# A change to a kernel

A Trainium2 kernel in raw Bass. Each change is traced through the code before it is run; then its result is given, and at the end why.

## The kernel

This version passes the check below. Parts that the changes do not touch are left out, as marked.

~~~python
from contextlib import ExitStack
import concourse.bass as bass
from concourse import mybir
from concourse.alu_op_type import AluOpType as ALU
ACT = mybir.ActivationFunctionType
AX = mybir.AxisListType
F32 = mybir.dt.float32
I32 = mybir.dt.int32
BF16 = mybir.dt.bfloat16
P = 128
C = 64
J = 4
F = J * C
TG = 8
GE = TG * P
SLOTS = 4
BANKS = 4
CH = 2
STRIP = P // BANKS
NEAR = 24
REACH = 88
# ... lines 22 to 30 left out
    def __init__(self, nodes, edges):
        self.nodes = nodes
        self.edges = edges
        self.tiles = -(-(nodes + REACH) // (2 * P))
        self.half = self.tiles * P
        self.chunks = -(-self.tiles // CH)
        self.rows = 2 * self.half
        self.groups = SLOTS * (-(-edges // (GE * SLOTS)))
        self.edge_tiles = self.groups * TG
        self.padded_edges = self.groups * GE
        self.full_tiles = -(-edges // P)
        self.dump = self.rows
        self.sum_rows = self.rows + P
        self.rounds = self.groups // SLOTS
        self.early = self.tiles - LATE
        self.hand_tiles = self.rounds // TURN
        self.node_from = self.rounds - self.early
# ... lines 48 to 52 left out
    def __init__(self, misfit, misfit_made, patterns, copied, up_out, sz):
        self.misfit, self.misfit_made = misfit, misfit_made
        self.patterns, self.copied, self.up_out = patterns, copied, up_out
        self.tiles, self.chunks = sz.tiles, sz.chunks
        self.counts = {}
# ... lines 58 to 71 left out
def at_least(engine, semaphore, value):
    if isinstance(value, int) and value <= 0:
        return
    engine.wait_ge(semaphore, value)
# ... lines 76 to 108 left out
    last = count // 2 - 2
# ... lines 110 to 117 left out
def slot_of(i, u, ahead=0):
    return i + (u + ahead) // SLOTS, (u + ahead) % SLOTS
def build(nc, x_cm, edges_in, hand_in, dst_pt, dst_rows, first_dst, rbf_in, w_up_dram, table_dram, out, sz):
    G = sz.groups
    with ExitStack() as top:
        def sem(name):
            return top.enter_context(nc.semaphore(name))
        def keep(name, shape, dt=F32):
            return top.enter_context(nc.sbuf_tensor(name, shape, dt))
# ... lines 127 to 129 left out
        fold_halves = keep("fold_halves", [P, P])
        x = keep("x", [P, sz.tiles, J, P])
        sums = keep("sums", [P, 2, sz.rows])
        table = keep("table", [P, WEIGHT_COLUMNS])
        at = 0
        parts = {}
# ... lines 136 to 139 left out
        eps_col = keep("eps_col", [P, 1])
# ... lines 141 to 144 left out
        base_i = keep("base_i", [P, G], I32)
# ... lines 146 to 157 left out
        with ExitStack() as ctx:
            def sb(name, shape, dt=F32):
                return ctx.enter_context(nc.sbuf_tensor(name, shape, dt))
# ... lines 161 to 175 left out
            up_ps = [[ctx.enter_context(nc.psum_tensor(f"up_ps{s}_{q}", [P, J, 2, C], F32))
# ... lines 177 to 233 left out
            def _(dve):
# ... lines 235 to 292 left out
                nc.vector.tensor_scalar(strip_at[:, :], strip_at[:, :], strip_lane[:, 0:1], None,
                                        ALU.add).then_inc(dve_step, 1)
                dve.wait_ge(table_in, 16)
                for h in range(2):
                    dots = w_m4[:, h * F + 2 * C:h * F + 3 * C]
                    nc.vector.tensor_scalar(dots, dots, float(3.0 ** -0.5), None, ALU.mult).then_inc(dve_step, 1)
                dve.wait_ge(dve_step, 12 + 2 * (BANKS - 1))
# ... lines 300 to 302 left out
            def _(pe):
                pe.wait_ge(w_up_in, 16)
                def project(k):
# ... lines 306 to 309 left out
                    for q, t in enumerate(chunks[k]):
                        for j in range(J):
                            last = nc.tensor.matmul(up_ps[s][q][:, j, :, :], x[:, t, j, :],
                                                    w_up[:, min(j, 1), :], start=True, stop=True)
                        last.then_inc(up_done, 1)
                for k in range(len(chunks)):
                    project(k)
# ... lines 317 to 332 stand in the diff
    def tiles_of(g, b):
        return min(2, max(0, full(g) - first_tile(b)))
    w_m1, w_m2, w_m3, w_m4 = parts["w_m1"], parts["w_m2"], parts["w_m3"], parts["w_m4"]
    with ExitStack() as ctx:
        def sb(name, shape, dt=F32):
            return ctx.enter_context(nc.sbuf_tensor("near_" + name, shape, dt))
        def ps(name, shape):
            return ctx.enter_context(nc.psum_tensor("near_" + name, shape, F32))
        def sem(name):
            return ctx.enter_context(nc.semaphore("near_" + name))
        X = [sb(f"X{s}", [P, TG + (s == SLOTS - 1), F]) for s in range(SLOTS)]
        hand_idx = sb("hand_idx", [1, P], I32)
        hid = sb("hid", [P, 4 * P])
        node.b.append(hid[:, :].rearrange("p (j n) -> p j n", j=J))
        hid3 = [sb(f"hid3_{s}", [P, 4 * P]) for s in range(2)]
        prod = [sb(f"prod{s}", [P, TG, 8, C]) for s in range(2)]
        hot = [sb(f"hot{s}", [P, TG, 4, NEAR]) for s in range(2)]
        strips = [sb(f"strips{s}", [P, F]) for s in range(2)]
        shift = [sb(f"shift{s}", [P, REACH]) for s in range(2)]
# ... lines 352 to 360 stand in the diff
        mark_ps = ps("mark_ps", [P, 512])
        lanes = mark_ps[:, 0:REACH]
        marks = mark_ps[:, P:P + TG * NEAR].rearrange("p (t w) -> p t w", t=TG)
        acc = mark_ps[:, 3 * P:4 * P]
        gathered = [sem(f"gathered{s}") for s in range(SLOTS)]
        mm1, mm2, mm3, mm4 = sem("mm1"), sem("mm2"), sem("mm3"), sem("mm4")
# ... lines 367 to 370 left out
        summed, strips_out = sem("summed"), sem("strips_out")
# ... lines 372 to 426 left out
        def _(pe):
# ... lines 428 to 435 left out
            def in_cells(weights, done):
                clear(pe, cells_cleared)
                for q in range(2):
                    for h in range(2):
                        rows = slice(h * C, (h + 1) * C)
                        nc.tensor.matmul(hid_ps[q * C:(q + 1) * C, h, :], weights[rows, rows],
                                         hid[rows, q * 2 * P:(q + 1) * 2 * P], start=True, stop=True).then_inc(done, 1)
# ... lines 443 to 448 left out
            def layer4(g, u, r):
                if r == 0:
                    pe.wait_ge(act3, g + 1)
                for k in range(2):
# ... lines 453 to 464 stand in the diff
                    pe.wait_ge(hot_done, g + 1)
                    pe.wait_ge(prod_done, BANKS * g + sum(tiles_of(g, b) > 0 for b in range(BANKS)))
                    at_least(pe, strips_out, g)
                    at_least(pe, added, g)
                for c in range(4):
                    for b in range(BANKS):
# ... lines 471 to 473 left out
                        rows = slice(strip_of(b), strip_of(b) + NEAR)
                        if c == 0:
                            done = nc.tensor.matmul(strip_ps[rows, :, :], hot[u % 2][:, t, 0, :],
# ... lines 477 to 481 left out
                if k == 1:
                    done.then_inc(summed, 1)
            def to_nodes(g, u):
# ... lines 485 to 489 left out
                done.then_inc(shifted, 1)
            def step(i, u, k, m, r):
                g = SLOTS * i + u
                static = isinstance(g, int)
                ni, nu = slot_of(i, u, 1)
                ahead = not (static and g + 1 >= G)
                here = not (static and g >= G)
                if ahead:
                    if k is not None and u == 0:
                        at_least(pe, node.o_squared, k)
                    if k is not None and u == 1:
                        pe.wait_ge(node.sq_done, k + 1)
                    layer1(ni, nu)
                if not (static and g < 2):
# ... lines 504 to 530 stand in the diff
                layer2(0, 0)
# ... lines 532 to 540 stand in the diff
                g = SLOTS * i + u
                out = (hid, hid, hid3[u % 2])[layer]
                act.wait_ge((mm1, mm2, mm3)[layer], (2, 4, 4)[layer] * (g + 1))
                if layer == 2:
                    at_least(act, mm4, BANKS * (g - 1))
                nc.scalar.activation(out[:, :].rearrange("p (r n) -> p r n", r=2), hid_ps, ACT.Silu).then_inc((act1, act2, act3)[layer], 1)
            def copy_strips(g, u):
                act.wait_ge(summed, g + 1)
                at_least(act, shifted, g - 1)
                nc.scalar.activation(strips[u % 2][:, :], sum_ps[:, 0:F], ACT.Copy).then_inc(strips_out, 1)
            def step(i, u, k, m, r):
                g = SLOTS * i + u
                static = isinstance(g, int)
                ni, nu = slot_of(i, u, 1)
                if not (static and g + 1 >= G):
                    silu(0, ni, nu)
                    silu(1, ni, nu)
# ... lines 558 to 564 stand in the diff
                if static and g == G - 1:
                    node.take(act, sz.early, 1, late_ps[sz.early], 0)
            with path.fast(act):
                path.begin(act)
                silu(0, 0, 0)
# ... lines 570 to 578 stand in the diff
                dve.wait_ge(loaded[u], 16 * n_in * (i + 1))
                at_least(dve, hot_done, g)
                at_least(dve, summed, g - 1)
                nc.vector.tensor_tensor(marks, lanes[:, 0:NEAR].unsqueeze(1).to_broadcast([P, TG, NEAR]),
                                        rel[:, bass.ds(g * TG, TG)].unsqueeze(2).to_broadcast([P, TG, NEAR]),
                                        ALU.is_equal).then_inc(marked, 1)
                dve.wait_ge(marked, g + 1)
                nc.vector.tensor_tensor(hot[u % 2][:, :, :, :],
                                        marks.unsqueeze(2).to_broadcast([P, TG, 4, NEAR]),
                                        sh[u][:, :, :].unsqueeze(3).to_broadcast([P, TG, 4, NEAR]),
                                        ALU.mult).then_inc(hot_done, 1)
# ... lines 590 to 594 left out
            def products(g, i, u, m, r, b):
# ... lines 596 to 598 left out
                t = from_t = slice(first_tile(b), first_tile(b) + n)
                if b == 0:
                    turn = TG * TURN - (u == SLOTS - 1)
                    dve.wait_ge(gathered[u], 16 * (turn * m + TG * r + full(g) - in_hand(u, m, r)))
                    at_least(dve, summed, g - 1)
                if b == BANKS - 1 and in_hand(u, m, r):
# ... lines 605 to 611 stand in the diff
                for v in range(2):
                    done = nc.vector.tensor_tensor(prod[u % 2][:, t, 1 + 3 * v:4 + 3 * v, :],
                                                   tpw_ps[b][:, 0:n, 1 + v:2 + v, :].to_broadcast([P, n, 3, C]),
                                                   x1, ALU.mult)
                done.then_inc(prod_done, 1)
            def add_nodes(g):
                first = dve.value_load(base_i[0:1, bass.ds(g, 1)], min_val=0, max_val=sz.rows - REACH)
                here = sums[:, :, bass.ds(first, REACH)]
                dve.wait_ge(shifted, g + 1)
                at_least(dve, added, g)
                nc.vector.tensor_tensor(here, node_ps, here, ALU.add).then_inc(added, 1)
            def step(i, u, k, m, r):
                g = SLOTS * i + u
# ... lines 625 to 634 stand in the diff
                if here:
                    for b in range(BANKS):
# ... lines 637 to 659 stand in the diff
    reduce_lag = 2
    copy_lag = 2
    scatter_lag = 3
    w_m1, w_m2, w_m3, w_m4 = parts["w_m1"], parts["w_m2"], parts["w_m3"], parts["w_m4"]
    with ExitStack() as ctx:
        def sb(name, shape, dt=F32):
            return ctx.enter_context(nc.sbuf_tensor("any_" + name, shape, dt))
        def ps(name, shape):
            return ctx.enter_context(nc.psum_tensor("any_" + name, shape, F32))
        def sem(name):
            return ctx.enter_context(nc.semaphore("any_" + name))
        room = sums[:, :, :].rearrange("p b n -> p (b n)")
        each = TG * (C + F)
        X = [room[:, s * each:(s + 1) * each].rearrange("p (t f) -> p t f", t=TG) for s in range(SLOTS)]
        part = room[:, SLOTS * each:(SLOTS + 1) * each].rearrange("p (t k c) -> p t k c", t=TG, k=5)
        hid1 = sb("hid1", [P, 4 * P])
        hid2 = sb("hid2", [P, 4 * P])
        hid3 = [sb(f"hid3_{s}", [P, 4 * P]) for s in range(2)]
        scaled = [sb(f"scaled{s}", [P, TG, 2, C]) for s in range(2)]
# ... lines 679 to 686 left out
        before = sb("before", [P, TG, P], BF16)
# ... lines 688 to 696 left out
        hid_ps = [ps(f"hid_ps{b}", [P, 4 * P]) for b in range(2)]
        tpw_ps = [ps(f"tpw_ps{b}", [P, 2, J, C]) for b in range(4)]
# ... lines 699 to 705 left out
        mm4 = sem("mm4")
# ... lines 707 to 715 left out
        summed = sem("summed")
# ... lines 717 to 797 left out
            def layer4(g, u, q):
                if q == 0:
                    pe.wait_ge(act3, g + 1)
                at_least(pe, part_done, 4 * g - 4 + q + 1)
                nc.tensor.matmul(tpw_ps[q][:, :, :, :], hid3[u % 2][:, q * P:(q + 1) * P],
                                 w_m4[:, :], start=True, stop=True).then_inc(mm4, 1)
# ... lines 804 to 1019 left out
def collect(nc, block, path, sz, sums_dram, identity, sums, node):
    tiles = sz.rows // P
    with ExitStack() as ctx:
        def sem(name):
            return ctx.enter_context(nc.semaphore("collect_" + name))
        def ps(name, shape):
            return ctx.enter_context(nc.psum_tensor("collect_" + name, shape, F32))
        rows = [ctx.enter_context(nc.sbuf_tensor(f"collect_rows{s}", [P, F], F32)) for s in range(2)]
        turn_ps = [ps(f"turn_ps{s}", [P, 2, P]) for s in range(2)]
        tile_ps = ps("tile_ps", [P, 2, 2 * P])
        acc = ps("acc", [P, P])
# ... lines 1031 to 1033 left out
        def _(sp):
            def load(i, s):
                n = 2 * i + s
                at_least(sp, turned, n - 1)
                sp.dma_start(rows[s][:, :], sums_dram[bass.ds(n * P, P), :]).then_inc(rows_in[s], 16)
            with path.general(sp):
                in_pairs(sp, load, tiles)
                sp.wait_ge(node.o_squared, sz.tiles)
        @block.tensor
        def _(pe):
            def turn(i, s):
# ... lines 1045 to 1047 left out
                for b in range(2):
                    done = nc.tensor.transpose(turn_ps[s][:, b, :], rows[s][:, b * P:(b + 1) * P], identity[:, :])
                done.then_inc(turned, 1)
            with path.general(pe):
                in_pairs(pe, turn, tiles)
                pe.wait_ge(kept, tiles)
                for k in range(sz.tiles):
# ... lines 1055 to 1060 stand in the diff
                n = 2 * i + s
                act.wait_ge(turned, n + 1)
                nc.scalar.activation(sums[:, :, bass.ds(n * P, P)], turn_ps[s][:, :, :], ACT.Copy).then_inc(kept, 1)
            with path.general(act):
                in_pairs(act, keep, tiles)
                for k in range(sz.tiles):
                    node.take(act, k, 0, tile_ps, k)
                    node.give(act, k, 0, tile_ps)
# ... lines 1069 to 1081 stand in the diff
            return ctx.enter_context(nc.semaphore("node_" + name))
        self.nc, self.sums = nc, sums
        self.x = x
        self.w_lin = parts["w_lin"].rearrange("p (v c) -> p v c", v=3)
        self.w_self, self.w_back = (parts[name].rearrange("p (v c) -> p v c", v=2) for name in ("w_self", "w_back"))
        self.poly0, self.poly1 = parts["poly0"], parts["poly1"]
        self.a = [sb(f"a{s}", [P, J, P]) for s in range(2)]
# ... lines 1089 to 1100 stand in the diff
        nc = self.nc
        for j in range(J):
            for h in range(2):
                done = nc.tensor.matmul(bank[:, j // 2, j % 2 * P:(j % 2 + 1) * P], self.w_lin[:, (0, 1, 2, 1)[j], C - h * C:C - h * C + P],
                                        self.sums[:, j // 2, bass.ds(k * (2 * P) + h * P, P)],
                                        start=h == 0, stop=h == 1)
        done.then_inc(self.a_done, 1)
# ... lines 1108 to 1117 stand in the diff
    def contract(self, dve, k, s, acc, part):
        nc, step = self.nc, self.poly_step
        a0, a1, vv = self.a[s][:, 0, :], self.a[s][:, 1:4, :], self.vv[s][:, :]
        if part == 0:
            at_least(dve, self.b_done, 2 * k)
            dve.wait_ge(self.a_out, k + 1)
            nc.vector.tensor_scalar(acc, a0, self.poly1[:, 2:3], self.poly1[:, 1:2], ALU.mult,
                                    ALU.add).then_inc(step, 1)
        if part == 1:
            dve.wait_ge(step, 7 * k + 1)
            nc.vector.tensor_tensor(acc, acc, a0, ALU.mult).then_inc(step, 1)
            dve.wait_ge(self.sq_done, k + 1)
            nc.vector.tensor_reduce(vv, self.a_sq[s][:, :, :].rearrange("p j n -> p n j"), AX.X,
                                    ALU.add).then_inc(step, 1)
        if part == 2:
            dve.wait_ge(step, 7 * k + 3)
            nc.vector.scalar_tensor_tensor(out=acc, in0=vv, scalar=self.poly1[:, 3:4], in1=acc, op0=ALU.mult,
                                           op1=ALU.add).then_inc(step, 1)
        if part == 3:
            dve.wait_ge(step, 7 * k + 4)
            nc.vector.scalar_tensor_tensor(out=self.b[s][:, 1:4, :], in0=acc.unsqueeze(1).to_broadcast([P, 3, P]),
                                           scalar=self.poly1[:, 0:1], in1=a1, op0=ALU.add,
                                           op1=ALU.mult).then_inc(self.b_done, 1)
        if part == 4:
            dve.wait_ge(self.b_done, 2 * k + 1)
            nc.vector.tensor_scalar(acc, a0, self.poly0[:, 3:4], self.poly0[:, 1:2], ALU.mult,
                                    ALU.add).then_inc(step, 1)
        if part == 5:
            dve.wait_ge(step, 7 * k + 5)
            nc.vector.tensor_tensor(acc, acc, a0, ALU.mult).then_inc(step, 1)
        if part == 6:
            dve.wait_ge(step, 7 * k + 6)
            nc.vector.scalar_tensor_tensor(out=acc, in0=vv, scalar=self.poly0[:, 4:5], in1=acc, op0=ALU.mult,
                                           op1=ALU.add).then_inc(step, 1)
        if part == 7:
            dve.wait_ge(step, 7 * k + 7)
            nc.vector.scalar_tensor_tensor(out=acc, in0=acc, scalar=self.poly0[:, 0:1], in1=a0, op0=ALU.add,
                                           op1=ALU.mult).then_inc(self.acc_done, 1)
        if part == 8:
            dve.wait_ge(self.acc_done, k + 1)
            nc.vector.scalar_tensor_tensor(out=self.b[s][:, 0, :], in0=vv, scalar=self.poly0[:, 2:3], in1=acc,
                                           op0=ALU.mult, op1=ALU.add).then_inc(self.b_done, 1)
    def back(self, pe, k, s, bank):
        nc, here, b = self.nc, self.x[:, bass.ds(k, 1), :, :], self.b[s]
        pe.wait_ge(self.b_done, 2 * k + 2)
        for at, comps, v in ((bank[:, 0, 0:P], slice(0, 1), 0), (bank[:, 0, P:2 * P], slice(1, 2), 1),
                             (bank[:, 1, :], slice(2, 4), 1)):
# ... lines 1165 to 1186 stand in the diff
        def sb(name, shape, dt=F32):
            return ctx.enter_context(nc.sbuf_tensor("fin_" + name, shape, dt))
        def ps(name, shape):
# ... lines 1190 to 1204 stand in the diff
        sd = [sb(f"sd{s}", [P, Q, 2]) for s in range(2)]
        rs = [sb(f"rs{s}", [P, Q, 2]) for s in range(2)]
# ... lines 1207 to 1216 stand in the diff
        moments_cleared = sem("moments_cleared")
        y_done = sem("y_done")
        scaled = sem("scaled")
        y_out = [sem(f"y_out{s}") for s in range(2)]
        @block.sync
        def _(sp):
            for m, tiles in enumerate(batches):
# ... lines 1224 to 1226 left out
                             y[s][:, 0:len(tiles), :, :].rearrange("p q h f -> p (q h) f")).then_inc(y_out[s], 16)
            for s in range(2):
# ... lines 1229 to 1242 stand in the diff
                pe.wait_ge(z_done, 2 * (m + 1))
                for q, t in enumerate(tiles):
# ... lines 1245 to 1247 left out
                    for j in range(1, J):
                        last = nc.tensor.transpose(z_ps[s][q][:, j, :], z[s][:, q, j, :],
                                                   identity[:, :])
# ... lines 1251 to 1276 stand in the diff
                s, used = m % 2, len(tiles)
                act.wait_ge(mv_done, 2 * tiles.stop)
                nc.scalar.activation(sd[s][:, 0:used, :], mv[s][:, 0:used, :, 1], ACT.Sqrt,
                                     bias=eps_col[:, 0:1]).then_inc(sd_done, 1)
# ... lines 1281 to 1284 left out
                for q in range(used):
                    for h in range(2):
                        last = nc.scalar.activation(y[s][:, q, h, :].rearrange("p (j c) -> p j c", j=J),
                                                    z_ps[s][q][:, :, h * C:(h + 1) * C], ACT.Identity,
                                                    bias=nb[s][:, q, h:h + 1], scale=rs[s][:, q, h:h + 1])
                    last.then_inc(y_done, 1)
# ... lines 1291 to 1319 stand in the diff
                of = slice(tiles.start, tiles.stop)
                used = len(tiles)
                nc.vector.scalar_tensor_tensor(out=z[s][:, 0:used, 1, :], in0=o[:, 0, of, 1, :], scalar=gain[:, 3:4],
                                               in1=x[:, of, 1, :], op0=ALU.mult, op1=ALU.add).then_inc(z_done, 1)
                nc.vector.scalar_tensor_tensor(
# ... lines 1325 to 1327 left out
                    op1=ALU.add).then_inc(z_done, 1)
            def moments(m):
# ... lines 1330 to 1341 left out
            def scales(m):
# ... lines 1343 to 1348 left out
                nc.vector.scalar_tensor_tensor(out=nb[s][:, 0:used, :], in0=mv[s][:, 0:used, :, 0], scalar=-1.0,
                                               in1=rs[s][:, 0:used, :], op0=ALU.mult, op1=ALU.mult).then_inc(nb_done, 1)
# ... lines 1351 to 1358 left out
def lay_out_weights(w):
# ... lines 1360 to 1365 left out
    def scalar_vector(name):
        return np.concatenate([two_blocks(w[name + "0"]), two_blocks(w[name + "1"])], axis=1)
    def on_parity(name, parity):
        rows = np.zeros((2 * C, 3 * C), w[name].dtype)
        rows[parity * C:(parity + 1) * C, C:2 * C] = w[name]
# ... lines 1371 to 1377 stand in the diff
        "w_m2": two_blocks(w["M2"]), "w_m3": two_blocks(w["M3"]), "w_m4": two_blocks(m4),
        "poly0": np.tile(w["Wc0"], (2, 1)), "poly1": np.tile(w["Wc1"], (2, 1)), "affine": np.tile(affine, (2, 1)),
    }
    return scalar_vector("W_up"), np.concatenate([parts[name] for name, _width in WEIGHT_PARTS], axis=1)
# ... lines 1382 to 1386 left out
    sz = Shapes(x.shape[0], src.shape[0])
# ... lines 1388 to 1418 left out
~~~

## The check

Each version is built for the chip and then run in the instruction-level simulator with its race detector on. The run must end, and the outputs must be finite and agree with the reference within bounds. A version can fail by a data race, a semaphore race, a deadlock, NaN or inf, wrong values, a read of memory that it has not written, or a refusal by the build. The simulator fills memory that was never written with NaN and refuses most reads of bytes that still belong to an earlier tile.

## Change 1, to the kernel above

~~~diff
--- before.py
+++ after.py
@@ -317,16 +317,16 @@
                 pe.wait_ge(far_made, 1)
                 nc.tensor.matmul(count_ps[:, :], ones[:, :], far[:, 0:1], start=True, stop=True).then_inc(counted, 1)
         path = Path(misfit, misfit_made, patterns, copied, up_out, sz)
-        node = NodeWork(nc, top, sz, x, sums, parts)
+        node = NodeWork(nc, top, sz, x, sums, parts, fold_halves)
         any_pool = edges_any(nc, block, path, sz, up_dram, sums_dram, dst_pt, dst_rows, load_edges, idx, sh, rbf,
                              loaded, parts, lane_col, base_i, sums)
         collect(nc, block, path, sz, sums_dram, identity, sums, node)
         edges_near(nc, block, path, sz, up_dram, hand_in, load_edges, idx, sh, rbf, loaded, parts, lane_row, rel, strip_at,
-                   base_i, sums, node)
+                   base_i, sums, eps_col, node)
         block.gpsimd(any_pool)
         finish(nc, block, sz, x, sums, out, identity, fold_halves, parts, eps_col, node)
 def edges_near(nc, block, path, sz, up_dram, hand_in, load_edges, idx, sh, rbf, loaded, parts, lane_row, rel, strip_at, base_i,
-               sums, node):
+               sums, eps_col, node):
     G = sz.groups
     def full(g):
         return min(TG, max(0, sz.full_tiles - g * TG)) if isinstance(g, int) else TG
@@ -352,9 +352,14 @@
         layers_ps = ps("layers_ps", [P, 2, 4 * P])
         hid_ps, tile_ps = layers_ps[:, :, 0:2 * P], layers_ps[:, :, 2 * P:4 * P]
         tpw_ps = [ps(f"tpw_ps{b}", [P, 2, J, C]) for b in range(BANKS)]
-        late_ps = {sz.early: hid_ps,
-                   sz.early + 1: tpw_ps[0][:, :, :, :].rearrange("p k j c -> p (k j c)").rearrange(
-                       "p (b n) -> p b n", b=2)}
+        product_banks = [bank[:, :, :, :].rearrange("p k j c -> p (k j c)") for bank in tpw_ps]
+        late_ps = {sz.early: product_banks[3].rearrange("p (b n) -> p b n", b=2),
+                   sz.early + 1: product_banks[0].rearrange("p (b n) -> p b n", b=2)}
+        assert tiles_of(G - 1, 3) == 0
+        for buffers, last in ((node.a, node.a[0]), (node.a_sq, node.a_sq[0]), (node.vv, node.vv[0]),
+                              (node.b, hid3[G % 2][:, :].rearrange("p (j n) -> p j n", j=J))):
+            buffers.append(last)
+        last_ps = product_banks[1][:, 0:P], product_banks[2][:, 0:3 * P].rearrange("p (j n) -> p j n", j=3)
         sum_ps = ps("sum_ps", [P, 512])
         strip_ps = sum_ps[:, 0:F].rearrange("p (j c) -> p j c", j=J)
         node_ps = sum_ps[:, F:F + 2 * REACH].rearrange("p (b n) -> p b n", b=2)
@@ -453,12 +458,14 @@
                     q = 2 * r + k
                     for h in range(2):
                         rows = slice(h * C, (h + 1) * C)
+                        if k >= tiles_of(g, 2 * r + h):
+                            continue
                         if k == 0:
                             at_least(pe, prod_done, BANKS * (g - 1) + 2 * r + h + 1)
                         done = nc.tensor.matmul(tpw_ps[2 * r + h][:, k, :, :],
                                                 hid3[u % 2][rows, q * P:(q + 1) * P],
                                                 w_m4[rows, h * F:(h + 1) * F], start=True, stop=True)
-                        if k == 1:
+                        if k == tiles_of(g, 2 * r + h) - 1:
                             done.then_inc(mm4, 1)
             def sum_strips(g, u, k):
                 if k == 0:
@@ -504,27 +511,30 @@
                     to_nodes(g - 2, u % 2)
                 if here:
                     layer4(g, u, 0)
+                    if not ahead:
+                        layer4(g, u, 1)
                 if ahead:
                     layer2(ni, nu)
                 if not (static and not 1 <= g <= G):
                     sum_strips(g - 1, (u - 1) % 2, 0)
                 if ahead:
                     layer3(ni, nu)
-                if here:
+                if here and ahead:
                     layer4(g, u, 1)
                 if k is not None and u in (0, SLOTS - 1) and ahead:
                     pe.wait_ge(act3, g + 2)
                 if k is not None and u == 0:
                     pe.wait_ge(added, g - 1)
                     node.linear(pe, k, 0, tile_ps)
-                if k is not None and u == SLOTS - 1:
+                if k is not None and u == SLOTS - 1 and ahead:
                     node.back(pe, k, 0, tile_ps)
                 if not (static and not 1 <= g <= G):
                     sum_strips(g - 1, (u - 1) % 2, 1)
                 if static and g == G - 1:
                     pe.wait_ge(added, G - 2)
-                    pe.wait_ge(node.o_squared, sz.early)
                     node.linear(pe, sz.early, 1, late_ps[sz.early])
+                if static and k == 0 and u == SLOTS - 1:
+                    node.centre_fold(pe, tile_ps)
             with path.fast(pe):
                 path.begin(pe)
                 layer1(0, 0)
@@ -532,9 +542,10 @@
                 layer3(0, 0)
                 run_steps(pe, step, sz, 2)
                 pe.wait_ge(added, G)
-                node.linear(pe, sz.early + 1, 0, late_ps[sz.early + 1])
+                node.linear(pe, sz.early + 1, 2, late_ps[sz.early + 1])
+                node.back(pe, sz.early - 1, 0, tile_ps)
                 node.back(pe, sz.early, 1, late_ps[sz.early])
-                node.back(pe, sz.early + 1, 0, late_ps[sz.early + 1])
+                node.back_apart(pe, sz.early + 1, 2, *last_ps)
         @block.scalar
         def _(act):
             def silu(layer, i, u):
@@ -558,7 +569,7 @@
                     silu(2, ni, nu)
                 if k is not None and u == 0:
                     node.take(act, k, 0, tile_ps, k)
-                if k is not None and u == SLOTS - 1:
+                if k is not None and u == SLOTS - 1 and not (static and g == G - 1):
                     node.give(act, k, 0, tile_ps)
                 if not (static and not 1 <= g <= G):
                     copy_strips(g - 1, (u - 1) % 2)
@@ -570,9 +581,11 @@
                 silu(1, 0, 0)
                 silu(2, 0, 0)
                 run_steps(act, step, sz, 1)
-                node.take(act, sz.early + 1, 0, late_ps[sz.early + 1], sz.early)
+                node.take(act, sz.early + 1, 2, late_ps[sz.early + 1], sz.early)
+                nc.scalar.activation(node.unused[:, :], eps_col[:, 0:1], ACT.Sqrt)
+                node.give(act, sz.early - 1, 0, tile_ps)
                 node.give(act, sz.early, 1, late_ps[sz.early])
-                node.give(act, sz.early + 1, 0, late_ps[sz.early + 1])
+                node.give_apart(act, sz.early + 1, 2, *last_ps)
         @block.vector
         def _(dve):
             def make_hot(g, i, u):
@@ -605,7 +618,7 @@
                     from_t = slice(TG - 2, TG + 1, 2)
                     for s in range(2):
                         dve.wait_ge(by_hand[s], 16 * hand_rows[s] * (m + 1))
-                dve.wait_ge(mm4, BANKS * g + b + 1)
+                dve.wait_ge(mm4, BANKS * g + sum(tiles_of(g, q) > 0 for q in range(b + 1)))
                 nc.vector.tensor_tensor(prod[u % 2][:, t, 0::7, :], tpw_ps[b][:, 0:n, 0::3, :],
                                         X[u][:, from_t, 0:C].unsqueeze(2).to_broadcast([P, n, 2, C]), ALU.mult)
                 x1 = X[u][:, from_t, C:F].rearrange("p t (k c) -> p t k c", k=3)
@@ -625,10 +638,10 @@
                 static = isinstance(g, int)
                 here = not (static and g >= G)
                 ni, nu = slot_of(i, u, 1)
-                if not (static and g < 2):
+                if not (static and (g < 2 or g == G - 1)):
                     add_nodes(g - 2)
                 if static and g == G:
-                    for part in range(9):
+                    for part in range(5):
                         node.contract(dve, sz.early, 1, acc, part)
                 if k is not None and u == 3:
                     node.contract(dve, k, 0, acc, 8)
@@ -637,23 +650,23 @@
                         products(g, i, u, m, r, b)
                         if k is not None and u in (1, 2):
                             node.contract(dve, k, 0, acc, BANKS * (u - 1) + b)
+                    if static and g == G - 2:
+                        add_nodes(g - 1)
                     make_shift(g, u)
-                if k is not None and u == 0 and not (static and k == 0):
-                    node.add_up(dve, k - 1)
                 if not (static and g + 1 >= G):
                     make_hot(g + 1, ni, nu)
             with path.fast(dve):
                 path.begin(dve)
                 nc.vector.memset(sum_ps[:, :], 0.0)
+                nc.vector.memset(node.moments[:, :, :], 0.0).then_inc(node.cleared, 1)
                 nc.vector.tensor_copy(lanes, lane_row[:, 0:REACH]).then_inc(ready, 1)
                 dve.wait_ge(ready, 1)
                 make_hot(0, 0, 0)
                 run_steps(dve, step, sz, 2)
-                node.add_up(dve, sz.early - 1)
+                for part in range(5, 9):
+                    node.contract(dve, sz.early, 1, acc, part)
                 for part in range(9):
-                    node.contract(dve, sz.early + 1, 0, acc, part)
-                for k in range(sz.early, sz.tiles):
-                    node.add_up(dve, k)
+                    node.contract(dve, sz.early + 1, 2, acc, part)
 def edges_any(nc, block, path, sz, up_dram, sums_dram, dst_pt, dst_rows, load_edges, idx, sh, rbf, loaded, parts,
               lane_col, base_i, sums):
     G = sz.groups
@@ -1055,6 +1068,8 @@
                     at_least(pe, node.o_squared, k)
                     node.linear(pe, k, 0, tile_ps)
                     node.back(pe, k, 0, tile_ps)
+                    if k == 0:
+                        node.centre_fold(pe, tile_ps)
         @block.scalar
         def _(act):
             def keep(i, s):
@@ -1069,13 +1084,12 @@
         @block.vector
         def _(dve):
             with path.general(dve):
+                nc.vector.memset(node.moments[:, :, :], 0.0).then_inc(node.cleared, 1)
                 for k in range(sz.tiles):
                     for part in range(9):
                         node.contract(dve, k, 0, acc[:, :], part)
-                for k in range(sz.tiles):
-                    node.add_up(dve, k)
 class NodeWork:
-    def __init__(self, nc, ctx, sz, x, sums, parts):
+    def __init__(self, nc, ctx, sz, x, sums, parts, fold_halves):
         def sb(name, shape):
             return ctx.enter_context(nc.sbuf_tensor("node_" + name, shape, F32))
         def sem(name):
@@ -1089,12 +1103,17 @@
         self.a_sq = [sb(f"a_sq{s}", [P, 3, P]) for s in range(2)]
         self.vv = [sb(f"vv{s}", [P, P]) for s in range(2)]
         self.b = [sb("b0", [P, J, P])]
-        self.o0_sums = sb("o0_sums", [P, sz.tiles])
-        self.o1_squares = sb("o1_squares", [P, 2, sz.tiles])
+        self.moments = sb("moments", [P, 4, sz.tiles])
+        self.centre = sb("centre", [P, 1])
+        self.fold_halves = fold_halves
+        self.unused = sb("unused", [P, 1])
+        self.whole, rest = divmod(sz.nodes, 2 * P)
+        self.rest = [min(max(rest - h * P, 0), P) for h in range(2)]
         self.a_done, self.a_out, self.sq_done = sem("a_done"), sem("a_out"), sem("sq_done")
         self.poly_step, self.acc_done, self.b_done = sem("poly_step"), sem("acc_done"), sem("b_done")
         self.o_done, self.o_out, self.o_squared = sem("o_done"), sem("o_out"), sem("o_squared")
-        self.o_summed = sem("o_summed")
+        self.o_vectors, self.cleared = sem("o_vectors"), sem("cleared")
+        self.centre_folded, self.centre_made = sem("centre_folded"), sem("centre_made")
     def outputs(self, k):
         return self.sums[:, :, bass.ds(k * (2 * P), 2 * P)]
     def linear(self, pe, k, s, bank):
@@ -1108,10 +1127,9 @@
     def take(self, act, k, s, bank, before):
         nc = self.nc
         act.wait_ge(self.a_done, k + 1)
-        at_least(act, self.o_done, before)
+        at_least(act, self.b_done, 2 * before)
         nc.scalar.activation(self.a[s][:, :, :].rearrange("p (b e) n -> p b (e n)", b=2), bank[:, :, :],
                              ACT.Copy).then_inc(self.a_out, 1)
-        at_least(act, self.o_squared, before)
         nc.scalar.activation(self.a_sq[s][:, 0, :], bank[:, 0, P:2 * P], ACT.Square)
         nc.scalar.activation(self.a_sq[s][:, 1:3, :].rearrange("p e n -> p (e n)"), bank[:, 1, :],
                              ACT.Square).then_inc(self.sq_done, 1)
@@ -1165,22 +1183,63 @@
             nc.tensor.matmul(at, self.w_self[:, v, :], here[:, 0, comps, :], start=True, stop=False)
             done = nc.tensor.matmul(at, self.w_back[:, v, :], b[:, comps, :], start=False, stop=True)
         done.then_inc(self.o_done, 1)
+    def back_apart(self, pe, k, s, bank0, bank1):
+        nc, here, b = self.nc, self.x[:, bass.ds(k, 1), :, :], self.b[s]
+        nc.tensor.matmul(bank1, self.w_self[:, 1, :], here[:, 0, 1:4, :], start=True, stop=False)
+        nc.tensor.matmul(bank0, self.w_self[:, 0, :], here[:, 0, 0, :], start=True, stop=False)
+        pe.wait_ge(self.b_done, 2 * k + 1)
+        nc.tensor.matmul(bank1, self.w_back[:, 1, :], b[:, 1:4, :], start=False, stop=True).then_inc(self.o_vectors, 1)
+        pe.wait_ge(self.b_done, 2 * k + 2)
+        nc.tensor.matmul(bank0, self.w_back[:, 0, :], b[:, 0, :], start=False, stop=True).then_inc(self.o_done, 1)
+    def centre_fold(self, pe, bank):
+        pe.wait_ge(self.o_out, 1)
+        self.nc.tensor.matmul(bank[:, 0, 0:1], self.fold_halves[:, :], self.moments[:, 0, 0:1], start=True,
+                              stop=True).then_inc(self.centre_folded, 1)
+    def centre_make(self, act, bank):
+        act.wait_ge(self.centre_folded, 1)
+        self.nc.scalar.activation(self.centre[:, :], bank[:, 0, 0:1], ACT.Copy,
+                                  scale=-1.0 / (2 * P)).then_inc(self.centre_made, 1)
+        act.wait_ge(self.centre_made, 1)
+    def squares(self, act, k, s, scalars, bank):
+        nc = self.nc
+        if not (isinstance(k, int) and k >= self.whole):
+            return nc.scalar.activation(bank, scalars, ACT.Square, bias=self.centre[:, 0:1],
+                                        accum_out=self.moments[:, 1, bass.ds(k, 1)])
+        for h, n in enumerate(self.rest):
+            rows = slice(h * C, (h + 1) * C)
+            if n > 0:
+                done = nc.scalar.activation(self.a_sq[s][rows, 0, 0:n], scalars[rows, 0:n], ACT.Square,
+                                            bias=self.centre[rows, 0:1], accum_out=self.moments[rows, 1, k:k + 1])
+        return done
     def give(self, act, k, s, bank):
-        nc = self.nc
+        nc, out = self.nc, self.outputs(k)
+        if isinstance(k, int) and k == 0:
+            act.wait_ge(self.cleared, 1)
         act.wait_ge(self.o_done, k + 1)
-        nc.scalar.activation(self.outputs(k), bank[:, :, :], ACT.Copy).then_inc(self.o_out, 1)
-        nc.scalar.activation(self.a_sq[s][:, 0, :], bank[:, 0, P:2 * P], ACT.Square,
-                             accum_out=self.o1_squares[:, 0, bass.ds(k, 1)])
-        nc.scalar.activation(self.a_sq[s][:, 1:3, :].rearrange("p e n -> p (e n)"), bank[:, 1, :], ACT.Square,
-                             accum_out=self.o1_squares[:, 1, bass.ds(k, 1)]).then_inc(self.o_squared, 1)
-    def add_up(self, dve, k):
-        dve.wait_ge(self.o_out, k + 1)
-        self.nc.vector.tensor_reduce(self.o0_sums[:, bass.ds(k, 1)], self.sums[:, 0, bass.ds(k * (2 * P), P)], AX.X,
-                                     ALU.add).then_inc(self.o_summed, 1)
+        nc.scalar.activation(out[:, 0, 0:P], bank[:, 0, 0:P], ACT.Copy, accum_out=self.moments[:, 0, bass.ds(k, 1)])
+        nc.scalar.activation(out[:, 0, P:2 * P], bank[:, 0, P:2 * P], ACT.Copy)
+        nc.scalar.activation(out[:, 1, :], bank[:, 1, :], ACT.Copy)
+        nc.scalar.activation(bank[:, 0, P:2 * P], bank[:, 0, P:2 * P], ACT.Square,
+                             accum_out=self.moments[:, 2, bass.ds(k, 1)])
+        nc.scalar.activation(bank[:, 1, :], bank[:, 1, :], ACT.Square,
+                             accum_out=self.moments[:, 3, bass.ds(k, 1)]).then_inc(self.o_out, 1)
+        scalars = bank[:, 0, 0:P]
+        if isinstance(k, int) and k == 0:
+            self.centre_make(act, bank)
+            scalars = out[:, 0, 0:P]
+        self.squares(act, k, s, scalars, bank[:, 0, 0:P]).then_inc(self.o_squared, 1)
+    def give_apart(self, act, k, s, bank0, bank1):
+        nc, out = self.nc, self.outputs(k)
+        act.wait_ge(self.o_vectors, 1)
+        nc.scalar.activation(out[:, 0, P:2 * P], bank1[:, 0, :], ACT.Copy)
+        nc.scalar.activation(out[:, 1, :], bank1[:, 1:3, :].rearrange("p e n -> p (e n)"), ACT.Copy)
+        nc.scalar.activation(self.a_sq[s][:, :, :], bank1, ACT.Square, accum_out=self.moments[:, 2, k:k + 1])
+        act.wait_ge(self.o_done, k + 1)
+        nc.scalar.activation(out[:, 0, 0:P], bank0, ACT.Copy, accum_out=self.moments[:, 0, k:k + 1])
+        self.squares(act, k, s, bank0, None).then_inc(self.o_squared, 1)
 def finish(nc, block, sz, x, sums, out, identity, fold_halves, parts, eps_col, node):
     Q = 2
     batches = [range(t, min(t + Q, sz.tiles)) for t in range(0, sz.tiles, Q)]
-    whole, rest = divmod(sz.nodes, 2 * P)
     affine = parts["affine"]
     o = sums[:, :, :].rearrange("p b (t e n) -> p b t e n", e=2, n=P)
     with ExitStack() as ctx:
@@ -1190,15 +1249,13 @@
             return ctx.enter_context(nc.psum_tensor("fin_" + name, shape, F32))
         def sem(name):
             return ctx.enter_context(nc.semaphore("fin_" + name))
-        squares = sb("squares", [P, sz.half])
-        unused = sb("unused", [P, 1])
         stat_ps = ps("stat_ps", [P, 4])
         total = sb("total", [P, 4])
-        mean = sb("mean", [P, 2])
-        power = sb("power", [P, 2])
+        mean = sb("mean", [P, 3])
+        power = sb("power", [P, 3])
         root = sb("root", [P, 2])
         gain = sb("gain", [P, 4])
-        shift = sb("shift", [P, 2])
+        shift = sb("shift", [P, 1])
         z = [sb(f"z{s}", [P, Q, J, P]) for s in range(2)]
         bn = [sb(f"bn{s}", [P, Q, 2, 6]) for s in range(2)]
         mv = [sb(f"mv{s}", [P, Q, 2, 2]) for s in range(2)]
@@ -1207,10 +1264,8 @@
         nb = [sb(f"nb{s}", [P, Q, 2]) for s in range(2)]
         y = [sb(f"y{s}", [P, Q, 2, F]) for s in range(2)]
         z_ps = [[ps(f"z_ps{s}_{q}", [P, J, P]) for q in range(Q)] for s in range(2)]
-        total0, mean_done, squares_done = sem("total0"), sem("mean_done"), sem("squares_done")
-        total3, stat_step = sem("total3"), sem("stat_step")
-        folded, power_done, root_done = sem("folded"), sem("power_done"), sem("root_done")
-        gain_step = sem("gain_step")
+        summed, folded, stat_step = sem("summed"), sem("folded"), sem("stat_step")
+        power_done, root_done, gain_step = sem("power_done"), sem("root_done"), sem("gain_step")
         z_done, z_turned = sem("z_done"), sem("z_turned")
         bn_step, mv_done, sd_done = sem("bn_step"), sem("mv_done"), sem("sd_done")
         rs_done, nb_done = sem("rs_done"), sem("nb_done")
@@ -1229,14 +1284,8 @@
                 sp.wait_ge(y_out[s], 16 * ((len(batches) + 1 - s) // 2))
         @block.tensor
         def _(pe):
-            pe.wait_ge(total0, 1)
-            nc.tensor.matmul(stat_ps[:, 0:1], fold_halves[:, :], total[:, 0:1], start=True,
-                             stop=True).then_inc(folded, 1)
-            pe.wait_ge(squares_done, 2)
-            pe.wait_ge(total3, 1)
-            pe.wait_ge(mean_done, 1)
-            nc.tensor.matmul(stat_ps[:, 1:4], fold_halves[:, :], total[:, 1:4], start=True,
-                             stop=True).then_inc(folded, 1)
+            pe.wait_ge(summed, 1)
+            nc.tensor.matmul(stat_ps[:, :], fold_halves[:, :], total[:, :], start=True, stop=True).then_inc(folded, 1)
             for m, tiles in enumerate(batches):
                 s = m % 2
                 pe.wait_ge(scaled, m + 1)
@@ -1251,26 +1300,14 @@
                     last.then_inc(z_turned, 1)
         @block.scalar
         def _(act):
-            nc.scalar.activation(unused[:, :], eps_col[:, 0:1], ACT.Sqrt)
-            act.wait_ge(mean_done, 1)
-            nc.scalar.activation(squares[:, 0:whole * P].rearrange("p (t n) -> p t n", n=P), o[:, 0, 0:whole, 0, :],
-                                 ACT.Square, bias=mean[:, 1:2], accum_out=total[:, 1:2]).then_inc(squares_done, 1)
-            act.wait_ge(total3, 1)
-            for h in range(2):
-                n = min(max(rest - h * P, 0), P)
-                if n > 0:
-                    rows = slice(h * C, (h + 1) * C)
-                    done = nc.scalar.activation(squares[rows, whole * P:whole * P + n], o[rows, 0, whole, 0, 0:n],
-                                                ACT.Square, bias=mean[rows, 1:2], accum_out=total[rows, 2:3])
-            done.then_inc(squares_done, 1)
             act.wait_ge(power_done, 2)
-            nc.scalar.activation(root[:, :], power[:, :], ACT.Sqrt, bias=eps_col[:, 0:1]).then_inc(root_done, 1)
+            nc.scalar.activation(root[:, :], power[:, 0:2], ACT.Sqrt, bias=eps_col[:, 0:1]).then_inc(root_done, 1)
             def scale_scalars(m):
                 tiles, s = batches[m], m % 2
                 at_least(act, z_turned, tiles.start - Q)
                 nc.scalar.activation(z[s][:, 0:len(tiles), 0, :], o[:, 0, tiles.start:tiles.stop, 0, :], ACT.Identity,
-                                     bias=shift[:, 1:2], scale=gain[:, 2:3]).then_inc(scaled, 1)
-            act.wait_ge(gain_step, 4)
+                                     bias=shift[:, 0:1], scale=gain[:, 2:3]).then_inc(scaled, 1)
+            act.wait_ge(gain_step, 3)
             for m in range(2):
                 scale_scalars(m)
             for m, tiles in enumerate(batches):
@@ -1291,29 +1328,29 @@
         @block.vector
         def _(dve):
             nodes = float(sz.nodes)
-            dve.wait_ge(node.o_summed, sz.tiles)
             dve.wait_ge(node.o_squared, sz.tiles)
-            nc.vector.tensor_reduce(total[:, 0:1], node.o0_sums[:, :], AX.X, ALU.add).then_inc(total0, 1)
-            nc.vector.tensor_reduce(total[:, 3:4], node.o1_squares[:, :, :], AX.XY, ALU.add)
-            nc.vector.memset(total[:, 2:3], 0.0).then_inc(total3, 1)
+            nc.vector.tensor_reduce(total[:, :], node.moments[:, :, :], AX.X, ALU.add).then_inc(summed, 1)
             dve.wait_ge(folded, 1)
-            nc.vector.tensor_scalar(mean[:, 0:1], stat_ps[:, 0:1], 1.0 / nodes, None, ALU.mult)
-            nc.vector.tensor_scalar(mean[:, 1:2], stat_ps[:, 0:1], -1.0 / nodes, None, ALU.mult).then_inc(mean_done, 1)
-            dve.wait_ge(folded, 2)
-            nc.vector.tensor_reduce(power[:, 0:1], stat_ps[:, 1:3], AX.X, ALU.add).then_inc(stat_step, 1)
-            nc.vector.tensor_scalar(power[:, 1:2], stat_ps[:, 3:4], 1.0 / (3 * nodes), None, ALU.mult).then_inc(power_done, 1)
+            nc.vector.scalar_tensor_tensor(out=mean[:, 0:1], in0=stat_ps[:, 0:1], scalar=1.0 / nodes,
+                                           in1=node.centre[:, :], op0=ALU.mult, op1=ALU.add).then_inc(stat_step, 1)
+            nc.vector.tensor_scalar(mean[:, 1:2], stat_ps[:, 0:1], -1.0 / nodes, None, ALU.mult)
+            nc.vector.tensor_scalar(power[:, 2:3], stat_ps[:, 1:2], 1.0 / nodes, None, ALU.mult)
+            nc.vector.tensor_reduce(mean[:, 2:3], stat_ps[:, 2:4], AX.X, ALU.add).then_inc(stat_step, 1)
             dve.wait_ge(stat_step, 1)
-            nc.vector.tensor_scalar(power[:, 0:1], power[:, 0:1], 1.0 / nodes, None, ALU.mult).then_inc(power_done, 1)
+            nc.vector.scalar_tensor_tensor(out=power[:, 0:1], in0=mean[:, 0:1], scalar=-1.0, in1=mean[:, 0:1],
+                                           op0=ALU.mult, op1=ALU.mult).then_inc(stat_step, 1)
+            dve.wait_ge(stat_step, 2)
+            nc.vector.tensor_scalar(power[:, 1:2], mean[:, 2:3], 1.0 / (3 * nodes), None,
+                                    ALU.mult).then_inc(power_done, 1)
+            dve.wait_ge(stat_step, 3)
+            nc.vector.tensor_tensor(power[:, 0:1], power[:, 0:1], power[:, 2:3], ALU.add).then_inc(power_done, 1)
             dve.wait_ge(root_done, 1)
             nc.vector.reciprocal(gain[:, 0:2], root[:, :]).then_inc(gain_step, 1)
             dve.wait_ge(gain_step, 1)
-            nc.vector.tensor_tensor(gain[:, 2:3], gain[:, 0:1], affine[:, 0:1], ALU.mult)
-            nc.vector.tensor_tensor(gain[:, 3:4], gain[:, 1:2], affine[:, 2:3], ALU.mult).then_inc(gain_step, 1)
+            nc.vector.tensor_tensor(gain[:, 2:4], gain[:, 0:2], affine[:, 0:2], ALU.mult).then_inc(gain_step, 1)
             dve.wait_ge(gain_step, 2)
-            nc.vector.tensor_tensor(shift[:, 0:1], mean[:, 1:2], gain[:, 2:3], ALU.mult).then_inc(gain_step, 1)
-            dve.wait_ge(gain_step, 3)
-            nc.vector.tensor_tensor(shift[:, 1:2], shift[:, 0:1], affine[:, 1:2], ALU.add).then_inc(gain_step, 1)
-            dve.wait_ge(gain_step, 4)
+            nc.vector.scalar_tensor_tensor(out=shift[:, :], in0=mean[:, 1:2], scalar=gain[:, 2:3], in1=affine[:, 2:3],
+                                           op0=ALU.mult, op1=ALU.add).then_inc(gain_step, 1)
             def residual(m):
                 tiles, s = batches[m], m % 2
                 at_least(dve, z_turned, tiles.start - Q)
@@ -1371,7 +1408,7 @@
         return rows
     w_lin = np.concatenate([on_parity("W_lin0", 0), on_parity("W_lin1", 1), on_parity("W_lin1", 0)], axis=1)
     m4 = np.concatenate([w["M4"][:, part * C:(part + 1) * C] for part in (0, 2, 3, 1)], axis=1)
-    affine = np.stack([w["gamma0"], w["beta0"], w["gamma1"]], axis=1)
+    affine = np.stack([w["gamma0"], w["gamma1"], w["beta0"]], axis=1)
     parts = {
         "w_lin": w_lin, "w_self": scalar_vector("Wsc"), "w_back": scalar_vector("WB"),
         "w_m1": np.tile(two_blocks(w["M1"]), (SLOTS, 1)),
~~~

### Trace

1. Hunks in order.
- `NodeWork` takes `fold_halves`; `edges_near` takes `eps_col`.
- `late_ps`: tile `early` moves to product bank 3, `early+1` stays in bank 0. Index 2 is appended to `a`, `a_sq`, `vv` (aliases of index 0) and `b` (`hid3[G % 2]`); `last_ps` uses banks 1 and 2.
- `layer4` skips absent tiles; `mm4` increments follow.
- PE, ACT and DVE tails: `back`/`give` of `early-1` go to the end, `add_nodes(G-3)` moves up, `contract(early)` is split 5+4, `add_up` is gone.
- `node.moments` is zeroed (`cleared`). `centre_fold`, `centre_make`, `squares`, `back_apart` and `give_apart` are new.
- `take` waits on `b_done`. `finish` uses one fold and new variance algebra; the affine columns are reordered.

2. Lists. `node.b` is `[b0]`, then `hid`, then `hid3[G % 2]`, so `b[2]` exists. The other lists had two members, so index 2 exists. G is a multiple of 4, so `b[2]` is `hid3[0]`, last read by `layer4(G-2)`. DVE writes it in `contract(early+1)` part 3, after `products(G-2)` waited on all four `mm4` counts of that group.

3. `mm4` totals. Symbolic g gives `tiles_of` 2 for each bank, hence 4 per group; `k == 1` increments as before. At G-1 a bank with one tile increments at k=0, an empty one never. Can the prefix count be met by the wrong bank? Loop order is k, then h. With full=2: bank 0 increments at k=1, bank 1 is skipped. With 4: bank 0, then bank 2. With 6: banks 0, 1 and 2 in turn, bank 3 empty by the assert. With 5 tiles, bank 1 would increment at k=0 before bank 0's second matmul, and DVE's wait of 4g+1 would pass early. The edge count and the body of `first_tile` are not printed, so this holds for one residue only and is not established.

4. `silu(2, g)` waits `mm4` at 4(g-1). For g=G-1 that is 4(G-2), supplied by groups 0..G-3. Satisfied.

5. Bank 3 at step G-1. PE waits `added, G-2` and then writes it with `linear(early)`. DVE step G-2 runs `products(G-2)` for b=0..3 and only then `add_nodes(G-3)`, the (G-2)th increment. DVE is strict FIFO, so the bank's last read is over. `layer4(G-1)` skips bank 3.

6. Does moving `add_nodes(G-3)` forward deadlock? It waits `shifted` G-2, which comes from `to_nodes(G-3)` at the start of PE step G-1. PE step G-2 needs `added` G-3, given at the start of DVE step G-2, and products of G-3, finished earlier. ACT copies strips G-3 in step G-2 after `summed` G-2. No arrow returns to DVE's blocked instruction among the printed waits. Later `add_nodes(G-2)` and `(G-1)` run at steps G and G+1; G-1 is skipped, so the total is G.

7. Centre handshake at k=0, u=3. PE: `back(0)`, `sum_strips`, then `centre_fold`, waiting `o_out` 1. ACT: `give(0)` waits `cleared`, `o_done` 1, copies, squares, increments `o_out`, then waits `centre_folded`. `sum_strips(g-1)` needs `strips_out` g-1, given in the previous ACT step, so PE reaches the fold. The later `copy_strips(g-1)` waits only on `summed` and `shifted`. The handshake terminates.

8. Is k=0 a static step? The removed `not (static and k == 0)` guarded `add_up(k - 1)`. That points to a peeled k=0 on DVE. `run_steps` is left out, so PE and ACT cannot be confirmed directly.

9. Data in that handshake. `moments[:,0,0]` is written by the first Copy; `o_out` sits on a later ACT instruction, and ACT's queue is strict FIFO (the Trainium skill's PSUM page). The fold overwrites `bank[:,0,0:1]` after the scalars reached `out`; ACT switches `scalars` to `out`. `centre_made` is waited before use as bias. In `give`, Copy precedes each in-place Square; operands are fp32, and ACT may read and write PSUM.

10. Bank conflicts. `tile_ps` shares banks with `hid_ps`. After `give(k)`, the next PE writer there is `layer1` at u=0, behind `at_least(pe, node.o_squared, k)`, on give's last instruction. The u=1 `layer1` waits `sq_done`. In the fold's interval ACT waits on it.

11. `take` no longer waits on `o_done`. The previous users of `a[0]` and `a_sq[0]` are contract's reads, closed by `b_done` 2k. For `early+1`, `before` is `early`: contracts 0..early-1 are over. `give_apart` squares into `a_sq[2]`, which is `a_sq[0]`, after `o_vectors`, which follows part 3 and hence part 1's read.

12. PE tail. `added` G follows all products, so banks 0, 1 and 2 are free. `back(early-1)` needs 2·early `b_done`, available from step G-1. `back(early)` waits 2·early+2, after `take(early)` finished reading bank 3. `o_done` reaches early, early+1, early+2, matching ACT's tail. `back_apart` keeps its two groups in different banks, each start then stop. ACT reads bank 2 while PE writes bank 1. No shared bank.

13. DVE tail. Parts 0..4 of `early` at step G use `acc`; no `make_hot` or products follow, so parts 5..8 find it intact. Part 5 waits `step` 7k+5. For early+1, part 0 waits `b_done` 2k.

14. Unwritten bytes. `moments[:,3,early+1]` and, for a short rest, half of `moments[:,1]` keep the memset zero. `unused` is only written. `centre` is written at k=0 on either path.

15. Rest handling. `squares` takes the rest branch for every `k >= self.whole`. If `rest` exceeds 168, `tiles` is `whole + 2`, and the padding tile would add centre² over rest columns a second time. The old code touched only tile `whole`. `sz.nodes` is not printed; for rest 1..168 only one such tile exists. Rest 0 would leave `done` unbound in the old code too. A value risk remains, scaled by centre² × rest / nodes.

16. `finish`. `mean[:,0]` = S/n + centre = mean − c; `power0` = E(x−c)² − (mean−c)²: the right variance. Waits: `stat_step` 1 covers mean0, 2 covers mean2, 3 covers power0 and the earlier power2. `power_done` reaches 2. `gain[:,2:4]` uses gamma0 and gamma1, `shift` uses `affine[:,2:3]`, now beta0. ACT waits `gain_step` 3. One `stat_ps` input per DVE instruction, the other in SBUF.

17. General path: `centre_fold` follows `back(0)`; `linear(1)` waits `o_squared` 1; the memset gives `cleared`. Consistent.

18. Weighing. No printed line forces a failure. Two conditional hazards depend on unseen sizes: padding counted twice (wrong values) and five tiles in the last group (race). The riskiest new access is the in-place squaring and centre fold in `tile_ps`, closed by `pe.wait_ge(self.o_out, 1)` and the `centre_folded` wait. The forecast is a pass, with wrong values as the main alternative.

Verdict before the run: it passes the check (chance of passing: 70 in 100).

### Result

The version failed with a data race.

~~~text
RaceCondition: Single-core race (core 0)
WRITE(node_a_sq0) without proper synchronization with prior op WRITE(node_a_sq0) which is Activation instruction #1046, but this WRITE is only synchronized with Activation instructions through #1030.
Prior Instruction I-16055 : ACT Activation out=[dt.float32@node_a_sq0_set:[[384, 128], [1, 384]], dt.float32@node_moments_set+74:[[100, 128], [1, 1]]] in=[dt.float32@near_tpw_ps2_set:[[512, 128], [1, 384]], 0, 1, 0] func=ActivationFunctionType.Square 
Current Instruction I-16058 : ACT Activation out=[dt.float32@node_a_sq0_set:[[384, 64], [1, 106]], dt.float32@node_moments_set+49:[[100, 64], [1, 1]]] in=[dt.float32@near_tpw_ps1_set:[[512, 64], [1, 106]], dt.float32@node_centre_set:[[1, 64], [1, 1]], 1, 0] func=ActivationFunctionType.Square  update:S[node_o_squared]++1
~~~

## Trying a fix

Both instructions are ACT Squares in `give_apart(act, sz.early + 1, 2, *last_ps)`. Prior I-16055, #1046, writes all 384 columns of `node_a_sq0`; current I-16058, from `squares`, writes 106 columns on 64 partitions again. The `moments` offsets 74 and 49 give 25 tiles and k = 24. Counting back past two copies, two six-instruction `give` calls and the dummy Sqrt, #1030 is the last Square of `take`. So `o_done` covers only that one; no wait covers #1046. The line set off by the change is `nc.scalar.activation(self.a_sq[s][:, :, :], bank1, ...)`. A repair needs a wait, an explicit drain or separate destinations. Squaring `bank1` in place, as `give` does, needs no semaphore. In `give`, the rest branch has no earlier `a_sq` write of its own, so it stays.

~~~diff
--- before.py
+++ after.py
@@ -1234,5 +1234,5 @@
         nc.scalar.activation(out[:, 0, P:2 * P], bank1[:, 0, :], ACT.Copy)
         nc.scalar.activation(out[:, 1, :], bank1[:, 1:3, :].rearrange("p e n -> p (e n)"), ACT.Copy)
-        nc.scalar.activation(self.a_sq[s][:, :, :], bank1, ACT.Square, accum_out=self.moments[:, 2, k:k + 1])
+        nc.scalar.activation(bank1, bank1, ACT.Square, accum_out=self.moments[:, 2, k:k + 1])
         act.wait_ge(self.o_done, k + 1)
         nc.scalar.activation(out[:, 0, 0:P], bank0, ACT.Copy, accum_out=self.moments[:, 0, k:k + 1])
~~~

The remaining write to `a_sq[2]` follows only the Squares of `take`, through #1030, which the message itself counts as synchronized. The in-place Square follows both copies out of `bank1` and the `o_vectors` wait, and only `accum_out` is needed from it. No count or allocation changes. A later PSUM user of that bank must be ordered behind `o_squared`, as `summed` does in `finish`. The main risk is a second fault in the statistics or in the general path. Chance of passing: 85 in 100.

The patched version failed with a data race.

~~~text
RaceCondition: Single-core race (core 0)
WRITE(near_tpw_ps2) without proper synchronization with prior op READ(near_tpw_ps2) which is Activation instruction #1044, but this WRITE is only synchronized with Activation instructions through #1030.
Prior Instruction I-16053 : ACT Activation wait:S[node_o_vectors]>=1 out=[dt.float32@sums_set+6272:[[12800, 128], [1, 128]]] in=[dt.float32@near_tpw_ps2_set:[[512, 128], [1, 128]], 0, 1, 0] func=ActivationFunctionType.Copy 
Current Instruction I-16055 : ACT Activation out=[dt.float32@near_tpw_ps2_set:[[512, 128], [1, 384]], dt.float32@node_moments_set+74:[[100, 128], [1, 1]]] in=[dt.float32@near_tpw_ps2_set:[[512, 128], [1, 384]], 0, 1, 0] func=ActivationFunctionType.Square 
~~~

### A second try, on top of the first

The first message is gone, but the patch fell short: it exchanged one unordered ACT pair for another. I-16053, #1044, is the Copy of `bank1[:, 0, :]` into `sums`; I-16055, #1046, is the in-place Square over all 384 columns of `near_tpw_ps2`. Nothing waits on ACT between them, so the write is synchronized only through #1030. In `give` each in-place Square covers the same slice as one Copy; that the detector therefore accepts it is only likely. Squaring into `a_sq[2]` had passed that point in the first run. The repair restores it and supplies what change 1 lacked: an increment on the Square's completion, awaited before `squares` overwrites 106 of its columns. A separate semaphore leaves every existing count alone.

~~~diff
--- before.py
+++ after.py
@@ -1114,4 +1114,5 @@
         self.o_done, self.o_out, self.o_squared = sem("o_done"), sem("o_out"), sem("o_squared")
         self.o_vectors, self.cleared = sem("o_vectors"), sem("cleared")
+        self.apart_squared = sem("apart_squared")
         self.centre_folded, self.centre_made = sem("centre_folded"), sem("centre_made")
     def outputs(self, k):
@@ -1234,7 +1235,9 @@
         nc.scalar.activation(out[:, 0, P:2 * P], bank1[:, 0, :], ACT.Copy)
         nc.scalar.activation(out[:, 1, :], bank1[:, 1:3, :].rearrange("p e n -> p (e n)"), ACT.Copy)
-        nc.scalar.activation(bank1, bank1, ACT.Square, accum_out=self.moments[:, 2, k:k + 1])
+        nc.scalar.activation(self.a_sq[s][:, :, :], bank1, ACT.Square,
+                             accum_out=self.moments[:, 2, k:k + 1]).then_inc(self.apart_squared, 1)
         act.wait_ge(self.o_done, k + 1)
         nc.scalar.activation(out[:, 0, 0:P], bank0, ACT.Copy, accum_out=self.moments[:, 0, k:k + 1])
+        act.wait_ge(self.apart_squared, 1)
         self.squares(act, k, s, bank0, None).then_inc(self.o_squared, 1)
 def finish(nc, block, sz, x, sums, out, identity, fold_halves, parts, eps_col, node):
~~~

The increment belongs to the Square that writes `a_sq[2]`, and ACT waits for it before the second write, so the first pair is ordered. `bank1` is only read, so the second pair no longer exists. The wait cannot deadlock, since its increment is issued earlier on ACT. One more semaphore is allocated; `give_apart` runs once, so a count of 1 suffices. A hidden fault in `finish` or the general path remains the main risk. Chance of passing: 86 in 100.

The patched version passed the check.

The run confirms that the `apart_squared` wait orders the two `a_sq[2]` writes and nothing else fails; the patched version was not run on a chip. It cures the reported race by a real wait, though no output is shown to depend on that order. The first try's "needs no semaphore" was false for the in-place Square, as the second run showed. No run tested the other hunks alone. The first try's "`o_done` covers only that one" is too narrow: it covers ACT through #1030. Why `give`'s in-place Squares are accepted remains unproven.

## Why change 1 failed

The deciding rule is the detector's, shown by both failing runs: when two accesses on ACT overlap and the later one writes, queue order alone did not satisfy it in these two cases. The first run shows it for write after write, the second for write after read. In each, completion of the earlier access had to be synchronised.

Before the change, the two Squares of `give` wrote disjoint parts of `a_sq`, and the centred squares went to `squares` in `finish`, whole tiles and rest in separate columns.

On the printed lines a chip would lose nothing by the original pair: both outputs are scratch that no later printed instruction reads, and the sums go to different `moments` columns.

The trace in hindsight. Step 11 was incomplete, though what it states holds. It checked that the square "into `a_sq[2]`, which is `a_sq[0]`" follows the reads of `contract`, then stopped. It never compared that write with the next one to the same buffer, inside `squares(act, k, s, bank0, None)` after one more Copy. Step 15 read the rest branch but only for its arithmetic, not for its output address. Step 9's use of ACT's strict FIFO is a different case: there a later instruction's increment tells PE that an earlier write is done, and the patched version keeps those lines.

Step 15's value risk does not arise: 24 whole tiles with rest 106 lie in its harmless range. Step 3's hazard with five tiles in the last group was conditional. Its lines stay in the patched version, in which the check raised nothing; nothing printed shows a run with such an edge count. Step 18 said that no printed line forces a failure, which was false for this rest.

To carry over. When a change gives an activation a throwaway output beside `accum_out`, list every other access to that scratch buffer on the same engine, through aliases and helper branches, and find the wait that covers the earlier one's completion. On ACT, do not rely on queue order to satisfy this checker where a write overlaps an earlier access, even if nobody reads the bytes.
